# A change to a kernel

A Trainium2 kernel in raw Bass. Each change is traced through the code before it is run; then its result is given, and at the end why.

## The inputs

From the reference program:

~~~python
kernel_name = 'mk_recurrent_d2_jaxref_r8_e56ce1'
~~~

The reference program's inputs, by name, type and shape:

~~~text
L0_attn_x: float32 [4, 512, 128]
L0_attn_Wq: float32 [128, 128]
L0_attn_Wk: float32 [128, 128]
L0_attn_Wv: float32 [128, 128]
L0_attn_Wo: float32 [128, 128]
L0_attn_bo: float32 [128]
L0_attn_lambda_q1: float32 [8]
L0_attn_lambda_k1: float32 [8]
L0_attn_lambda_q2: float32 [8]
L0_attn_lambda_k2: float32 [8]
L0_attn_delta_gain: float32 [8]
L0_attn_cos_head_delta: float32 [8]
L0_attn_cos_logit_scale_raw: float32 []
L0_attn_subln_weight: float32 [16]
L0_ffn_Wqkv: float32 [384, 128]
L0_ffn_bqkv: float32 [384]
L0_ffn_Wo: float32 [128, 128]
L0_ffn_bo: float32 [128]
L0_ffn_g1: float32 [128]
L0_ffn_be1: float32 [128]
L0_ffn_g2: float32 [128]
L0_ffn_be2: float32 [128]
L0_ffn_Wg: float32 [8, 128]
L0_ffn_W1: float32 [8, 128, 512]
L0_ffn_b1: float32 [8, 512]
L0_ffn_W2: float32 [8, 512, 128]
L0_ffn_b2: float32 [8, 128]
L1_attn_in_proj_w: float32 [4, 512, 128]
L1_attn_conv_w: float32 [4, 256, 4]
L1_attn_conv_b: float32 [4, 256]
L1_attn_x_proj_w: float32 [4, 40, 256]
L1_attn_dt_proj_w: float32 [4, 256, 8]
L1_attn_dt_proj_b: float32 [4, 256]
L1_attn_A_log: float32 [4, 256, 16]
L1_attn_D: float32 [4, 256]
L1_attn_out_proj_w: float32 [4, 128, 256]
L1_ffn_router_w: float32 [8, 128]
L1_ffn_rg: float32 [8, 128, 512]
L1_ffn_ru: float32 [8, 128, 512]
L1_ffn_rd: float32 [8, 512, 128]
L1_ffn_sg: float32 [128, 1024]
L1_ffn_su: float32 [128, 1024]
L1_ffn_sd: float32 [1024, 128]
~~~

## The kernel

This version passes the check below. Parts that the changes do not touch are left out, as marked.

~~~python
import concourse.bass as bass
from concourse import mybir
from contextlib import ExitStack
fp32 = mybir.dt.float32
bf16 = mybir.dt.bfloat16
u32 = mybir.dt.uint32
ALU = mybir.AluOpType
ACT = mybir.ActivationFunctionType
AX = mybir.AxisListType
P = 128
B, N, D = 4, 512, 128
T = B * N
# ... lines 13 to 17 left out
    def __init__(self, engine, semaphore, start=0):
        self.engine, self.semaphore, self.done = engine, semaphore, start
    def __call__(self, instruction, then=None):
# ... lines 21 to 32 left out
def build_stages(nc, A, out):
    keep = ExitStack()
    with keep:
        def sb(stack, name, shape, dtype=fp32):
            return stack.enter_context(nc.sbuf_tensor(name, shape, dtype))
# ... lines 38 to 56 left out
        with keep0:
# ... lines 58 to 90 left out
            with st1:
# ... lines 92 to 137 left out
                with nc.Block() as block:
# ... lines 139 to 321 left out
                    def _(pool):
# ... lines 323 to 356 left out
                        for v in range(16):
                            weigh_values(v)
                            if v in (4, 6, 9, 12):
                                take_low_q((4, 6, 9, 12).index(v))
                    @block.scalar
                    def _(act):
# ... lines 363 to 390 left out
                        def norm_y(b):
                            act.wait_ge(s_yf, b + 1)
                            for t in range(4 * b, 4 * b + 4):
                                last = nc.scalar.activation(Y1[:, t, :], Y1[:, t, :], ACT.Identity, bias=off[:, t:t + 1], scale=rstd[:, t:t + 1])
# ... lines 395 to 544 left out
            with st2:
# ... lines 546 to 580 left out
                sem = lambda name: st2.enter_context(nc.semaphore(name))
# ... lines 582 to 597 left out
                with nc.Block() as block:
                    @block.sync
                    def _(sp):
# ... lines 601 to 626 left out
                        def turn(q, more):
                            for k in range(PER):
                                if more or k + AHEAD < PER:
# ... lines 630 to 634 left out
                                if k in (4, 5) and more:
# ... lines 636 to 645 left out
                    def _(pool):
# ... lines 647 to 682 left out
                        def turn(q, more):
                            for k in range(PER):
                                if k == PER // 2 and more:
                                    next_head(q, 0)
                                if more or k + AHEAD < PER:
                                    pool.wait_ge(s_dn, blk(q, k + 1))
                                    gather_weights(q, q * PER + (k + AHEAD), k % 2, k + AHEAD)
                            if more:
# ... lines 691 to 695 left out
                    def _(pe):
# ... lines 697 to 738 left out
                        def weigh(q, u, pair):
# ... lines 740 to 744 left out
                            for m in range(2):
                                for s in range(2):
                                    j = 2 * s + m
                                    mb = 2 * pair + m
                                    last = nc.tensor.matmul(bank_pv[32 * j:32 * j + 32, :], vh[i][:, 4 * b + mb, :], ex[:, u % 2, mb, s, :],
                                                            start=(pair == 0), stop=(pair == 1), tile_position=(0, 32 * j), skip_group_check=True)
# ... lines 751 to 937 left out
            with st3:
# ... lines 939 to 955 left out
                sem = lambda name: st3.enter_context(nc.semaphore(name))
# ... lines 957 to 963 left out
                with nc.Block() as block:
# ... lines 965 to 983 left out
                    def _(act):
                        def normed(b, dst, src, r, o, turn):
                            act.wait_ge(s_fac, 4 * turn + b + 1)
                            for t in range(4 * b, 4 * b + 4):
                                last = nc.scalar.activation(dst[:, t, :], src[:, t, :], ACT.Identity, bias=o[:, t:t + 1], scale=r[:, t:t + 1])
# ... lines 989 to 1100 left out
        with st4:
# ... lines 1102 to 1145 left out
            sem = lambda name: st4.enter_context(nc.semaphore(name))
# ... lines 1147 to 1157 left out
            with nc.Block() as block:
                @block.sync
                def _(sp):
# ... lines 1161 to 1198 left out
                    def turn(q, more):
                        for i in range(2):
                            if more:
# ... lines 1202 to 1260 left out
                def _(pe):
                    for s in (s_gu, s_od, s_tp, s_gu8, s_ed):
                        pe.sem_inc(s, LEAD)
                    mm = nc.tensor.matmul
                    pe.wait_ge(s_wr, 16 * 2)
                    for t in range(NT):
                        last = mm(r_bank[:, NE * t:NE * t + NE], XT[:, t // 4, P * (t % 4):P * (t % 4) + P], w_r[:, :], start=True, stop=True)
                    last.then_inc(s_lg4, 1)
                    pe.wait_ge(s_w4, 16 * 3)
                    def shared(c, fs):
                        for f in fs:
                            pe.wait_ge(s_hd, at(c, 8, f - 1))
                            mm(g_bank[f % 2][:, :], w_sg[:, P * f:P * f + P], XT[:, bass.ds(c, 1), :], start=True, stop=True)
                            mm(u_bank[f % 2][:, :], w_su[:, P * f:P * f + P], XT[:, bass.ds(c, 1), :], start=True, stop=True).then_inc(s_gu, 1)
                    def shared_down(c):
                        pe.wait_ge(s_hd, at(c, 8, 8))
                        pe.wait_ge(s_oc, at(c, 1, 0))
                        for t in range(4):
                            for f in range(8):
                                last = mm(o_bank[:, t, :], hid[:, 0, f, P * t:P * t + P], w_sd[:, f, :], start=(f == 0), stop=(f == 7))
# ... lines 1281 to 1284 left out
                    mm(x_bank[:, 0:P], below[:, :], sel[:, :, :].rearrange("p t e -> p (t e)"), start=True, stop=False)
                    mm(x_bank[:, 0:P], ones[:, :], cum[0][:, 0:NT, :].rearrange("p t e -> p (t e)"), start=False, stop=True).then_inc(s_rk, 1)
# ... lines 1287 to 1302 left out
                    def gate_up(q, i, f):
# ... lines 1304 to 1307 left out
                        mm(g_bank[f % 2][:, 0:CAP], w_rg[i][:, P * f:P * f + P], xgT[:, i, :], start=True, stop=True)
                        mm(u_bank[f % 2][:, 0:CAP], w_ru[i][:, P * f:P * f + P], xgT[:, i, :], start=True, stop=True).then_inc(s_gu8, 1)
                    def experts(q, more):
                        for i in range(2):
# ... lines 1312 to 1315 left out
                            elif more:
# ... lines 1317 to 1321 left out
                            elif more:
# ... lines 1323 to 1325 left out
                            for k in range(3):
                                r = min(P, CAP - P * k)
                                for f in range(4):
                                    last = mm(e_bank[0:r, k, :], hid[:, i, f, P * k:P * k + r], w_rd[i][:, f, :], start=(f == 0), stop=(f == 3))
# ... lines 1330 to 1336 left out
                def _(act):
# ... lines 1338 to 1367 left out
                    def experts(q, more):
                        for i in range(2):
# ... lines 1370 to 1373 left out
                            elif more:
# ... lines 1375 to 1379 left out
                            elif more:
# ... lines 1381 to 1453 left out
                        link(TT(cand[:, :, :], oh[i][:, :, :], kept[:, :, :], ALU.mult))
                        link(nc.vector.tensor_reduce(cols[:, 8 + i, :], cand[:, :, :], AX.X, ALU.add))
                    link(TT(share[:, :, :], cols[:, 3:5, :], cols[:, 8:10, :], ALU.mult))
                    dve.wait_ge(s_id, 32)
                    link(nc.vector.tensor_scalar(home[:, :], starts[:, :], lane[:, 0:1], None, ALU.add))
                    link(nc.vector.tensor_scalar(XR[:, :, D], home[:, :], -1.0, TOP, ALU.mult, ALU.add))
                    link(nc.vector.tensor_copy(XR[:, :, D + 1], share[:, 0, :]), s_rows)
                    with dve.Fori(1, 4) as c:
                        for f in range(8):
                            hidden(c, f)
                    with dve.Fori(0, 4) as q:
                        for i in range(2):
                            n = lambda per, k: at(q, 2 * per, i * per + k)
                            def take_homes():
                                dve.wait_ge(s_xg[i], q * 48 + 48)
                                dve.wait_ge(s_home, n(1, -1))
                                nc.vector.tensor_copy(part_of[:, i, :], xg[i][:, :, D + 1])
                                nc.vector.tensor_scalar(to_f[:, i, :], xg[i][:, :, D], -1.0, TOP, ALU.mult, ALU.add).then_inc(s_turned4, 1)
                                dve.wait_ge(s_turned4, q * 2 + (i + 1))
                                nc.vector.tensor_copy(to_u[i][:, :], to_f[:, i, :]).then_inc(s_to, 1)
                            for f in range(4):
                                if f == 2:
                                    take_homes()
                                dve.wait_ge(s_si8, n(4, f + 1))
                                if f == 0:
                                    dve.wait_ge(s_ed, n(1, -1))
                                TT(hid[:, i, f, 0:CAP], sil[:, f % 2, 0:CAP], u_bank[f % 2][:, 0:CAP], ALU.mult).then_inc(s_hd8, 1)
        keepx.close()
        st5 = ExitStack()
        with st5:
            UN = 32
            DR, HR, MR, GROUPS = 8, 8, 12, 4
            y_bank = [st5.enter_context(nc.psum_tensor(f"y_bank{i}", [P, 512], fp32)) for i in range(2)]
            dbx = [st5.enter_context(nc.psum_tensor(f"dbx{i}", [P, 512], fp32)) for i in range(3)]
            slots = st5.enter_context(nc.psum_tensor("slots", [P, 3, 512], fp32))
            slot = [slots[:, i, :] for i in range(3)]
            x_slot = [slot[1], slot[0]]
# ... lines 1491 to 1497 stand in the diff
            d_all = sb(st5, "d_all", [P, 4, 2])
            d_cur = sb(st5, "d_cur", [P, 2])
            d_diag = eo4[:, 0, 0:2, :]
            a_all = sb(st5, "a_all", [P, 4, UN])
            a_cur = sb(st5, "a_cur", [P, UN])
            fold = sb(st5, "fold_sb", [P, 32])
            dtr = sb(st5, "dtr", [P, 2, 8, 512])
            scaled = sb(st5, "scaled", [P, 3, 4, 8, 4, 32])
            Cc = sb(st5, "Cc", [P, 4, 512])
            BT = sb(st5, "BT", [P, 2, 4, 16])
            xc = sb(st5, "xc", [P, 2, 2, 512])
            du = sb(st5, "du", [P, 2, 512])
# ... lines 1510 to 1516 stand in the diff
            spread = hcm[:, MR - 1, :].rearrange("p (j c) -> p j c", c=P)
            back = dtr[:, 1, :, :].rearrange("p (i a) (t d) -> p i (a t) d", i=2, d=D)
            sem = lambda name: st5.enter_context(nc.semaphore(name))
            s_cst, s_wpre, s_wpost, s_wz, s_zero = map(sem, ("consts5", "pre_weights", "post_weights", "z_weights", "w_dt_cleared"))
            s_xi, s_z, s_xp, s_btp, s_dtp, s_dup, s_op = map(sem, ("xi_in_psum", "z_in_psum", "xproj_in_psum", "bT_in_psum", "dt_in_psum", "duT_in_psum", "out_in_psum"))
            s_xc, s_zs, s_dbc, s_dut, s_bt, s_ab, s_ln, s_out = map(sem, ("xc_ready", "zs_ready", "dbc_ready", "duT_ready", "bT_ready", "abs_and_exp_ready", "softplus_log", "x_of_layer"))
            s_ac, s_dd = map(sem, ("a_negated_and_of_layer", "d_diag_ready"))
            s_dt, s_dtc, s_dun, s_yv = map(sem, ("dt_in_psum_ready", "dt_copied", "du_ready", "yv_ready"))
            s_k = [sem(f"scaled_by_b{k}") for k in range(GROUPS)]
            s_bx, s_dec, s_sc, s_hc, s_ys, s_fm = map(sem, ("dbx_in_psum", "decay_ready", "scan_done", "hc_ready", "y_started", "hcm_folded"))
            s_bst, s_dst, s_cb = sem("bc_stored"), sem("dt_stored"), [sem(f"c_spread{k}") for k in range(GROUPS)]
            s_dtr = [sem(f"dt_spread{i}") for i in range(2)]
            s_gz, s_fin, s_turn, s_dsp, s_dcp = map(sem, ("ones_ready5", "mixture_steps", "turns_taken", "first_dt_spread", "first_dtr_ready"))
            s_gath = sem("shares_loaded")
            s_g6, s_t6, s_r6, s_x6 = map(sem, ("gate_ready", "s_by_token", "x_steps", "x_loaded"))
            s_o6 = sem("out_stored")
            x_last = dtr[:, 0, 0:4, :].rearrange("p a (t d) -> p (a t) d", d=D)
            turn_slot = (1, 0, 1, 0)
            units = [(p // 8, p % 8) for p in range(UN)]
            buffer_of = lambda l, n, k: (4 * (4 * l + n) + k) % 3
            ring_of = lambda l, b, p: (UN * (4 * l + b) + p) % MR
            at = lambda l, n, per, k: l * (4 * per) + (per * n + k)
            by_parity = lambda l, n, per: l * (2 * per) + per * (n // 2 + 1)
            def wait(engine, semaphore, value):
                if not (isinstance(value, int) and value <= 0):
                    engine.wait_ge(semaphore, value)
            bank_of = [p % 3 for p in range(6)] + [0, 1] + [p % 3 for p in range(24)]
            freed_by = lambda p: max([q for q in range(p) if bank_of[q] == bank_of[p]] + [q - UN for q in range(UN) if bank_of[q] == bank_of[p]])
            first = lambda l, b: isinstance(l, int) and l == 0 and b == 0
            layer = lambda l, n: l + 1 if n >= 4 else l
            more = lambda l, n: not (l == 3 and n >= 4)
            hc_after = [p // 2 * 2 + 2 for p in range(UN)]
            with nc.Block() as block:
                @block.sync
                def _(sp):
                    def turn(semaphore, value):
                        if not (isinstance(value, int) and value <= 0):
# ... lines 1554 to 1559 left out
                    def load_pre(l):
# ... lines 1561 to 1563 left out
                        for r, columns in ((0, slice(0, P)), (64, slice(P, 2 * P))):
                            sp.dma_start(w_dt[r:r + 8, columns], one(A["w_dt"])[:, :, columns].rearrange("o p e -> p (o e)")).then_inc(s_wpre, 16)
                        for r, h in ((40, 0), (72, 1)):
                            sp.dma_start(w_dt[r:r + 1, P * h:P * h + P].rearrange("o (h p) -> o h p", p=P), one(A["pre_cols"])[:, :, 2 + h:3 + h].rearrange("o p h -> o h p"), allow_slow_non_contiguous=True).then_inc(s_wpre, 16)
# ... lines 1568 to 1570 left out
                    def store_bc(l, n):
                        turn(s_dbc, at(l, n, 1, 1))
                        sp.dma_start(bc_dram[n % 2], dbc[8:40, :]).then_inc(s_bst, 16)
# ... lines 1574 to 1589 left out
                    def step(l, b):
# ... lines 1591 to 1593 left out
                        if not more(l, b + 1):
# ... lines 1595 to 1604 left out
                        if b == 2 and l < 3:
                            turn(s_dtp, at(l, 3, 2, 2))
# ... lines 1607 to 1644 left out
                def _(pool):
                    nc.gpsimd.memset(w_dt[:, :], 0.0).then_inc(s_zero, 1)
# ... lines 1647 to 1652 left out
                    def scale_by_b(l, n, k, x):
                        j, kk = x % 4, x // 4
                        if x % 8 == 0:
                            wait(pool, s_bx, at(l, n - 1, UN, 8 * k + 16))
                            pool.wait_ge(s_bt, at(l, n, 1, 1))
                            pool.wait_ge(s_dut, at(l, n, 1, 1))
                        nc.gpsimd.tensor_scalar(scaled[:, buffer_of(l, n, k), kk, :, j, :], duT[:, n % 2, kk, :].rearrange("p (g c) -> p g c", c=32),
                                                BT[:, n % 2, kk, 4 * k + j:4 * k + j + 1], 1.0, ALU.mult, ALU.mult).then_inc(s_k[k], 1)
# ... lines 1661 to 1671 left out
                    def step(l, b):
                        for p in range(1, UN, 2):
                            weigh(l, b, p)
                            if first(l, b) and p in (1, 3):
                                for x in range(4 * p - 4, 4 * p + 4):
                                    scale_by_b(l, b, 1, x)
                            elif first(l, b) and p in (5, 7):
                                for x in range(2 * p - 10, 2 * p - 6):
                                    scale_by_b(l, b, 2, x)
                            elif p in own_scales and not first(l, b):
                                k, some = own_scales[p]
                                for x in some:
                                    scale_by_b(l, b, k, x)
                            if p >= 23 and more(l, b + 1):
                                k, some = (1, (p - 23, p - 22)) if p < 31 else (2, (0, 1))
                                for x in some:
                                    scale_by_b(l, b + 1, k, x)
                    pool.wait_ge(s_bt, 1)
                    pool.wait_ge(s_dut, 1)
                    for x in range(10, 16):
                        scale_by_b(0, 0, 0, x)
# ... lines 1693 to 1698 left out
                def _(pe):
                    mm = nc.tensor.matmul
                    def xi(l, n, h, taps, dst=x_slot):
                        if taps[0] == 0:
                            if h == 1:
                                if layer(l, n) == 0:
                                    pe.wait_ge(s_wc, 16)
                                else:
                                    pe.wait_ge(s_win, 128 + 16 * layer(l, n))
                                if n >= 4:
                                    pe.wait_ge(s_out, at(l, n - 4, 1, 1))
                                else:
                                    wait(pe, s_out, at(l, n, 1, 1) - 4)
                                if dst is x_slot and not first(l, n):
                                    wait(pe, s_dtc, at(l, n - 1, 1, 2))
                            elif dst is x_slot:
                                wait(pe, s_dut, at(l, n, 1, 0))
                                wait(pe, s_k[0], at(l, n, 16, -8))
                        for d in taps:
                            last = mm(dst[h][:, d:512], w_tap[:, 3 - d, P * h:P * h + P], XT[:, n % 4, 0:512 - d], start=(d == 0), stop=(d == 3))
                        if taps[-1] == 3:
                            last.then_inc(s_xi, 1)
                    def z(l, n, h):
                        wait(pe, s_wz, layer(l, n) * 16)
                        pe.wait_ge(s_dut, at(l, n, 1, 1))
                        if h == 1:
                            pe.wait_ge(s_k[0], at(l, n, 16, 16))
                            wait(pe, s_out, at(l, n, 1, -1))
                        elif not first(l, n) and more(l, n + 1):
                            pe.wait_ge(s_xc, at(l, n + 1, 2, 1))
                        e = 256 + P * h
                        mm(slot[2 * h][:, :], w_in[:, e:e + P], XT[:, n % 4, :], start=True, stop=True).then_inc(s_z, 1)
                    def x_proj(l, n, h):
                        if h == 0:
                            if not first(l, n):
                                pe.wait_ge(s_zs, at(l, n - 1, 1, 1))
                            pe.wait_ge(s_xc, at(l, n, 2, 2))
                            pe.wait_ge(s_wpre, layer(l, n) * 112 + 112)
                        last = mm(slot[2][0:73, :], w_xp[:, h, :], xc[:, n % 2, h, :], start=(h == 0), stop=(h == 1))
                        if h == 1:
                            last.then_inc(s_xp, 1)
                    def turn_b(l, n):
                        pe.wait_ge(s_dbc, at(l, n, 1, 1))
                        for kk in range(4):
                            last = nc.tensor.transpose(slot[2][:, 40 * kk:40 * kk + 40], dbc[0:40, P * kk:P * kk + P], ident[0:40, 0:40])
                        last.then_inc(s_btp, 1)
# ... lines 1745 to 1751 stand in the diff
                            wait(pe, s_out, at(l, n - 1, 1, 0))
                        else:
                            pe.wait_ge(s_dtc, at(l, n, 1, 2))
                        pe.wait_ge(s_dun, at(l, n, 2, 2))
                        for q in range(4):
                            kk = 2 * i + q // 2
                            last = nc.tensor.transpose(slot[1 + i][:, P * q:P * q + P], du[:, q % 2, P * kk:P * kk + P], ident[:, :])
                        last.then_inc(s_dup, 1)
                    def out_proj(l, b, h):
                        if h == 0:
                            if more(l, b + 2):
                                pe.wait_ge(s_bt, at(l, b, 1, 3))
                            elif b == 2:
                                pe.wait_ge(s_zs, at(l, 3, 1, 1))
                            wait(pe, s_out, at(l, b, 1, 0))
                            pe.wait_ge(s_yv, at(l, b, 2, 2))
                            pe.wait_ge(s_wpost, l * 16 + (0 if b < 0 else 16))
                        last = mm(slot[2][:, :], w_out[:, h, :], zs[:, b % 2, h, :], start=(h == 0), stop=(h == 1))
                        if h == 1:
                            last.then_inc(s_op, 1)
                    def input_of(l, b, p):
                        k, g = units[p]
                        if g == 0:
                            pe.wait_ge(s_k[k], at(l, b, 16, 16))
                        if first(l, b) and p == 0:
                            pe.wait_ge(s_dcp, 8)
                        wait(pe, s_sc, at(l, b, UN, freed_by(p) + 1))
                        for kk in range(4):
                            last = nc.tensor.transpose(dbx[bank_of[p]][:, P * kk:P * kk + P], scaled[:, buffer_of(l, b, k), kk, g, :, :].rearrange("p j c -> p (j c)"), ident[:, :])
                        last.then_inc(s_bx, 1)
                    def start_y(l, b, h):
                        if h == 0:
                            pe.wait_ge(s_dd, l * 2 + 2)
                        wait(pe, s_yv, at(l, b, 2, h - 1))
                        for q in range(4):
                            c = slice(32 * q, 32 * q + 32)
                            last = mm(y_bank[h][c, :], d_diag[:, h, c], xc[:, b % 2, h, :], start=True, stop=False, tile_position=(0, 32 * q), skip_group_check=True)
                        last.then_inc(s_ys, 1)
                    def fold_quad(l, b, k, h):
                        p = 8 * k + 4 * h
                        pe.wait_ge(s_hc, at(l, b, UN, p + 4))
                        for q in range(4):
                            last = mm(y_bank[h][32 * q:32 * q + 32, :], fold[:, :], hcm[:, ring_of(l, b, p + q), :], start=False, stop=(k == 3), tile_position=(0, 32 * q), skip_group_check=True)
                        last.then_inc(s_fm, 1)
                    def step(l, b):
                        n = b + 1
                        for v in range(UN):
                            input_of(l, b, v)
                            if first(l, b) and v == 2:
                                xi(0, 1, 0, (2, 3), y_bank)
                                for h in (1, 0):
                                    z(0, 0, h)
                            late = 2 if first(l, b) else 0
                            if more(l, n):
                                if v == (3 if late else 0):
                                    for h in range(2):
                                        x_proj(l, n, h)
                                if v == 4 + late:
                                    dt_proj(l, n)
                                if v == (8 if late else 6):
                                    turn_b(l, n)
                                if v in (16, 18):
                                    turn_du(l, n, (v - 16) // 2)
                                if v == 29:
# ... lines 1816 to 1825 stand in the diff
                                if v == 6:
                                    fold_quad(l, b - 1, 3, 1)
                                if v in (11, 12):
                                    out_proj(l, b - 1, v - 11)
                            if v in (9, 10):
                                start_y(l, b, v - 9)
                            if v == 12:
                                fold_quad(l, b, 0, 0)
                            if v == 14:
                                fold_quad(l, b, 0, 1)
                            if v == 18:
                                fold_quad(l, b, 1, 0)
                            if v == 22:
                                fold_quad(l, b, 1, 1)
                            if v == 25:
                                fold_quad(l, b, 2, 0)
                            if v == 30:
                                fold_quad(l, b, 2, 1)
                            if l == 3 and b == 3 and v in (3, 6, 24):
                                turn_out((3, 6, 24).index(v))
                    def turn_out(b):
                        pe.wait_ge(s_out, at(3, b, 1, 1))
                        if b < 2:
                            pe.wait_ge(s_zs, at(3, 3, 1, 1))
                        else:
                            pe.wait_ge(s_r6, 2 * b - 3)
                        for t in range(4):
                            last = nc.tensor.transpose(slot[turn_slot[b]][:, P * t:P * t + P], XT[:, b, P * t:P * t + P], ident[:, :])
                        last.then_inc(s_t6, 1)
                    every = (0, 1, 2, 3)
                    for h in (1, 0):
                        xi(0, 0, h, every)
                    for h in range(2):
                        x_proj(0, 0, h)
                    turn_b(0, 0)
                    dt_proj(0, 0)
                    xi(0, 1, 1, every, y_bank)
                    xi(0, 1, 0, (0, 1), y_bank)
                    for h in range(2):
                        turn_du(0, 0, h)
                    pe.wait_ge(s_cst, 64)
                    for g in range(8):
                        pe.wait_ge(s_dtc, g // 4 + 1)
                        wait(pe, s_dcp, g - 2)
                        mm(dbx[g % 3][:, :], spread[:, g % 4, :], dt[:, g // 4, :], start=True, stop=True).then_inc(s_dsp, 1)
                    for b in range(4):
                        step(0, b)
                    for l in range(1, 4):
                        for b in range(4):
                            step(l, b)
                    fold_quad(3, 3, 3, 0)
                    fold_quad(3, 3, 3, 1)
                    for h in range(2):
                        out_proj(3, 3, h)
                    turn_out(3)
                @block.scalar
                def _(act):
                    def silu_xi(l, n, src=x_slot):
                        act.wait_ge(s_wpre, layer(l, n) * 112 + 112)
                        wait(act, s_ys, at(l, n - 1, 2, 0))
                        for h in (1, 0):
                            act.wait_ge(s_xi, at(l, n, 2, 2 - h))
                            nc.scalar.activation(xc[:, n % 2, h, :], src[h][:, :], ACT.Silu, bias=pre_cols[:, h:h + 1]).then_inc(s_xc, 1)
                    def silu_z(l, b):
                        wait(act, s_op, at(l, b, 1, -1))
                        act.wait_ge(s_z, at(l, b, 2, 2))
                        nc.scalar.activation(zs[:, b % 2, :, :], slots[:, 0:3:2, :], ACT.Silu).then_inc(s_zs, 1)
                    def copy_dbc(l, n):
# ... lines 1894 to 1900 stand in the diff
                        nc.scalar.activation(duT[:, n % 2, :, :].rearrange("p k c -> p (k c)"), slots[:, 1:3, :].rearrange("p i c -> p (i c)"), ACT.Copy).then_inc(s_dut, 1)
                    def copy_bt(l, n):
                        wait(act, s_k[2], at(l, n - 1, 16, 0))
                        act.wait_ge(s_btp, at(l, n, 1, 1))
                        nc.scalar.activation(BT[:, n % 2, :, :], slot[2][:, 0:160].rearrange("p (k c) -> p k c", c=40)[:, :, 8:24], ACT.Copy).then_inc(s_bt, 1)
                    def abs_dt(l, n):
                        wait(act, s_dst, at(l, n - 1, 16, 0))
                        act.wait_ge(s_dtp, at(l, n, 2, 2))
                        nc.scalar.activation(dt[:, :, :], slots[:, 0:2, :], ACT.Abs).then_inc(s_ab, 1)
                    def copy_dt(l, n):
                        act.wait_ge(s_dun, at(l, n, 2, 2))
                        nc.scalar.activation(dt[:, :, :], slots[:, 0:2, :], ACT.Copy).then_inc(s_dtc, 1)
                    def copy_first_dt(h):
                        act.wait_ge(s_dun, h + 1)
                        nc.scalar.activation(dt[:, h, :], slot[h][:, :], ACT.Copy).then_inc(s_dtc, 1)
                    def exp_dt(l, n):
                        act.wait_ge(s_ab, at(l, n, 2, 1))
                        nc.scalar.activation(dt[:, :, :], dt[:, :, :], ACT.Exp, scale=-1.0).then_inc(s_ab, 1)
                    def log_dt(l, n):
                        act.wait_ge(s_ab, at(l, n, 2, 2))
                        nc.scalar.activation(dt[:, :, :], dt[:, :, :], ACT.Ln, bias=1.0).then_inc(s_ln, 1)
                    def copy_out(l, b):
                        act.wait_ge(s_op, at(l, b, 1, 1))
                        nc.scalar.activation(XT[:, b % 4, :], slot[2][:, :], ACT.Copy).then_inc(s_out, 1)
                    def scale_by_b(l, n, k, x):
                        j, kk = x % 4, x // 4
                        if x % 8 == 0:
                            wait(act, s_bx, at(l, n - 1, UN, 8 * k + 16))
                            act.wait_ge(s_bt, at(l, n, 1, 1))
                            act.wait_ge(s_dut, at(l, n, 1, 1))
                        nc.scalar.activation(scaled[:, buffer_of(l, n, k), kk, :, j, :], duT[:, n % 2, kk, :].rearrange("p (g c) -> p g c", c=32),
                                             ACT.Copy, scale=BT[:, n % 2, kk, 4 * k + j:4 * k + j + 1]).then_inc(s_k[k], 1)
                    def d_of_layer(l):
                        wait(act, s_ys, at(l, 0, 2, 0))
                        nc.scalar.activation(d_cur[:, :], d_all[:, bass.ds(l, 1), :].rearrange("p l h -> p (l h)"), ACT.Copy).then_inc(s_ac, 1)
                        act.wait_ge(s_ac, l * 2 + 4)
# ... lines 1937 to 1942 left out
                    def decay(l, b, p):
                        k, g = units[p]
                        if first(l, b):
                            act.wait_ge(s_dcp, g + 1)
                        elif p == 0:
                            act.wait_ge(s_dtr[b % 2], by_parity(l, b, 64) - 64 * (1 - b % 2))
                        wait(act, s_sc, at(l, b, UN, p - DR + 1))
                        nc.scalar.activation(dec[:, p % DR, :], dtr[:, b % 2, g, :], ACT.Exp, scale=a_cur[:, 4 * g + k:4 * g + k + 1]).then_inc(s_dec, 1)
                    def step(l, b):
                        n = b + 1
                        if b == 0 and not first(l, b):
                            a_of_layer(l)
                        for w in range(UN):
                            decay(l, b, w)
                            if w == 1 and not first(l, b):
                                if more(l, n):
                                    silu_xi(l, n)
                                silu_z(l, b)
                                act.preload_act_table_set("natural_log_exp_and_others")
                            if w == 5 and first(l, b):
                                silu_xi(0, 1, y_bank)
                                silu_z(0, 0)
                                act.wait_ge(s_fin, 4)
                                nc.scalar.activation(GATE[:, :, :], GATE[:, :, :], ACT.Silu).then_inc(s_g6, 1)
                                act.preload_act_table_set("natural_log_exp_and_others")
                            if b == 0 and w == 6:
                                d_of_layer(l)
                            if more(l, n):
                                if w == (6 if first(l, b) else 3):
                                    copy_dbc(l, n)
                                if w == (9 if first(l, b) else 7):
                                    copy_bt(l, n)
                                if w == 8:
                                    abs_dt(l, n)
                                if w == 9:
                                    exp_dt(l, n)
                                if w == 10:
                                    log_dt(l, n)
                                if w == 15:
                                    copy_dt(l, n)
                                if w == 21:
                                    copy_dut(l, n)
                                if w >= 28:
                                    scale_by_b(l, n, 1, w - 20)
                            if w == 16 and not first(l, b):
                                copy_out(l, b - 1)
                            if w in (2, 4) and not first(l, b):
                                for x in (w + 10, w + 11):
                                    scale_by_b(l, b, 1, x)
                            if w in own_scales:
                                k, x = own_scales[w]
                                scale_by_b(l, b, k, x)
                                scale_by_b(l, b, k, x + 1)
                    own_scales = {5: (2, 8), 6: (2, 10), 11: (2, 12), 12: (2, 14), 13: (3, 0), 14: (3, 2), 16: (3, 4), 17: (3, 6), 19: (3, 8), 20: (3, 10), 22: (3, 12), 23: (3, 14)}
                    silu_xi(0, 0)
                    act.preload_act_table_set("natural_log_exp_and_others")
                    copy_dbc(0, 0)
                    copy_bt(0, 0)
                    abs_dt(0, 0)
                    exp_dt(0, 0)
                    log_dt(0, 0)
                    for h in range(2):
                        copy_first_dt(h)
                    act.wait_ge(s_cst, 64)
                    flat = a_all[:, :, :].rearrange("p l u -> p (l u)")
                    nc.scalar.activation(flat, flat, ACT.Exp).then_inc(s_ac, 1)
                    act.wait_ge(s_ac, 1)
                    nc.scalar.activation(flat, flat, ACT.Copy, scale=-1.0).then_inc(s_ac, 1)
                    act.wait_ge(s_ac, 2)
                    a_of_layer(0)
                    copy_dut(0, 0)
                    for x in range(10):
                        scale_by_b(0, 0, 0, x)
                    for b in range(4):
                        step(0, b)
                    for l in range(1, 4):
                        for b in range(4):
                            step(l, b)
                    copy_out(3, 3)
# ... lines 2022 to 2027 stand in the diff
                            dve.wait_ge(s_ln, at(l, n, 1, 1))
                        nc.vector.scalar_tensor_tensor(slot[h][:, :], slot[h][:, :], 0.0, dt[:, h, :], ALU.max, ALU.add).then_inc(s_dt, 1)
                    def make_du(l, n, h):
                        wait(dve, s_dup, at(l, n, 2, 0))
                        dve.wait_ge(s_dt, at(l, n, 2, h + 1))
                        dve.wait_ge(s_xc, at(l, n, 2, 2))
                        TT(du[:, h, :], slot[h][:, :], xc[:, n % 2, h, :], ALU.mult).then_inc(s_dun, 1)
                    def gate_y(l, b, h):
                        if h == 0:
                            dve.wait_ge(s_fm, at(l, b, 8, 8))
                            dve.wait_ge(s_zs, at(l, b, 1, 1))
                        TT(zs[:, b % 2, h, :], y_bank[h][:, :], zs[:, b % 2, h, :], ALU.mult).then_inc(s_yv, 1)
                    def mix(i, h):
                        dve.wait_ge(s_gath, 64)
                        if i == 1:
                            dve.wait_ge(s_fin, h + 1)
                        TT(GATE[:, 8 * h:8 * h + 8, :], GATE[:, 8 * h:8 * h + 8, :], back[:, i, 8 * h:8 * h + 8, :], ALU.add).then_inc(s_fin, 1)
                    def scale_by_b(l, n, kk):
                        if kk == 0:
                            wait(dve, s_bx, at(l, n - 1, UN, 16))
                            dve.wait_ge(s_bt, at(l, n, 1, 1))
                            dve.wait_ge(s_dut, at(l, n, 1, 1))
                        columns = 256 * (kk % 2)
                        TT(scaled[:, buffer_of(l, n, 0), kk, :, :, :],
                           slot[1 + kk // 2][:, columns:columns + 256].rearrange("p (g c) -> p g c", c=32).unsqueeze(2).broadcast_to([P, 8, 4, 32]),
                           BT[:, n % 2, kk, 0:4].unsqueeze(1).unsqueeze(3).broadcast_to([P, 8, 4, 32]), ALU.mult).then_inc(s_k[0], 4)
                    def scan(l, b, p):
                        k, g = units[p]
                        dve.wait_ge(s_dec, at(l, b, UN, p + 1))
                        dve.wait_ge(s_bx, at(l, b, UN, p + 1))
                        wait(dve, s_hc, at(l, b, UN, hc_after[p - HR] if p >= HR else hc_after[p - HR + UN] - UN))
                        nc.vector.tensor_tensor_scan(hs[:, p % HR, :], dec[:, p % DR, :], dbx[bank_of[p]][:, :], 0.0, ALU.mult, ALU.add).then_inc(s_sc, 1)
                    def step(l, b):
# ... lines 2061 to 2068 stand in the diff
                                gate_out((9, 14, 29).index(u))
                            if u in (9, 10) and more(l, n):
                                make_dt(l, n, u - 9)
                            if u in (10, 11) and more(l, n):
                                make_du(l, n, u - 10)
                    def gate_out(b):
                        tl = slice(4 * b, 4 * b + 4)
                        dve.wait_ge(s_t6, b + 1)
                        dve.wait_ge(s_g6, 1)
                        TT(GATE[:, tl, :], slot[turn_slot[b]].rearrange("p (t d) -> p t d", d=D), GATE[:, tl, :], ALU.mult).then_inc(s_r6, 1)
                        dve.wait_ge(s_r6, 2 * b + 1)
                        dve.wait_ge(s_x6, 16)
                        TT(x_last[:, tl, :], x_last[:, tl, :], GATE[:, tl, :], ALU.add).then_inc(s_r6, 1)
                    for h in range(2):
                        make_dt(0, 0, h)
                        make_du(0, 0, h)
                    for i in range(2):
                        for h in range(2):
                            mix(i, h)
                    for g in range(8):
                        dve.wait_ge(s_dsp, g + 1)
                        nc.vector.tensor_copy(dtr[:, 0, g, :], dbx[g % 3][:, :]).then_inc(s_dcp, 1)
                    for b in range(4):
                        step(0, b)
                    for l in range(1, 4):
                        for b in range(4):
                            step(l, b)
                    for h in range(2):
                        gate_y(3, 3, h)
                    gate_out(3)
def laid_out(i):
    import numpy as np
    f = lambda name: np.asarray(i[name])
    row = lambda name: np.ascontiguousarray(f(name).reshape(-1))
    t2 = lambda a: np.ascontiguousarray(np.swapaxes(a, -1, -2))
    L = 4
    wrap = lambda a, n=1: np.concatenate([a, a[:n]], 0)
    part = np.arange(128)
    spread = np.stack([(np.arange(128)[:, None] == 32 * j + part[None] % 32) for j in range(4)], 1).astype(np.float32)
    a = {
# ... lines 2109 to 2122 left out
        "w_dt": wrap(t2(f("L1_attn_dt_proj_w"))),
# ... lines 2124 to 2146 left out
~~~

## The check

Each version is built for the chip and then run in the instruction-level simulator with its race detector on. The run must end, and the outputs must be finite and agree with the reference within bounds. A version can fail by a data race, a semaphore race, a deadlock, NaN or inf, wrong values, a read of memory that it has not written, or a refusal by the build. The simulator fills memory that was never written with NaN and refuses most reads of bytes that still belong to an earlier tile.

## Change 1, to the kernel above

~~~diff
--- before.py
+++ after.py
@@ -1491,7 +1491,7 @@
             dt_dram = nc.dram_tensor("dt_turn", [2, 256, 512], fp32).ap()
             bc_dram = nc.dram_tensor("bc_turn", [2, 32, 512], fp32).ap()
             w_xp = sb(st5, "w_xp", [P, 2, 73])
-            w_dt = sb(st5, "w_dt", [73, 256])
+            w_dt = sb(st5, "w_dt", [P, 256])
             one_row = sb(st5, "one_row", [73, 1])
             pre_cols = sb(st5, "pre_cols", [P, 4])
             w_out = sb(st5, "w_out", [P, 2, D])
@@ -1510,7 +1510,7 @@
             zs = sb(st5, "zs", [P, 2, 2, 512])
             dt = sb(st5, "dt", [P, 2, 512])
             duT = sb(st5, "duT", [P, 2, 4, 256])
-            dbc = sb(st5, "dbc", [73, 512])
+            dbc = sb(st5, "dbc", [P, 512])
             dec = sb(st5, "decay", [P, DR, 512])
             hs = sb(st5, "hs", [P, HR, 512])
             hcm = sb(st5, "hcm", [P, MR, 512])
@@ -1745,7 +1745,7 @@
                     def dt_proj(l, n):
                         pe.wait_ge(s_dbc, at(l, n, 1, 1))
                         mm(slot[0][:, :], w_dt[0:64, 0:P], dbc[0:64, :], start=True, stop=True, tile_position=(0, 0)).then_inc(s_dtp, 1)
-                        mm(slot[1][:, :], w_dt[64:73, P:2 * P], dbc[64:73, :], start=True, stop=True, tile_position=(64, 0)).then_inc(s_dtp, 1)
+                        mm(slot[1][:, :], w_dt[64:P, P:2 * P], dbc[64:P, :], start=True, stop=True, tile_position=(64, 0)).then_inc(s_dtp, 1)
                     def turn_du(l, n, i):
                         if i == 1:
                             pe.wait_ge(s_bt, at(l, n, 1, 1))
@@ -1816,10 +1816,10 @@
                                     for h in (1, 0):
                                         z(l, n, h)
                             if more(l, n + 1):
-                                if v in (17, 19, 20, 22):
-                                    xi(l, n + 1, 1, ((17, 19, 20, 22).index(v),))
-                                if v in (24, 25, 26, 27):
-                                    xi(l, n + 1, 0, ((24, 25, 26, 27).index(v),))
+                                if v in (17, 19, 20, 21):
+                                    xi(l, n + 1, 1, ((17, 19, 20, 21).index(v),))
+                                if v in (23, 24, 25, 26):
+                                    xi(l, n + 1, 0, (v - 23,))
                             if not first(l, b):
                                 if v == 1:
                                     fold_quad(l, b - 1, 3, 0)
@@ -1894,7 +1894,7 @@
                         wait(act, s_bst, at(l, n, 16, 0))
                         act.wait_ge(s_gz, 1)
                         act.wait_ge(s_xp, at(l, n, 1, 1))
-                        nc.scalar.activation(dbc[:, :], slot[2][0:73, :], ACT.Identity, bias=one_row[:, 0:1]).then_inc(s_dbc, 1)
+                        nc.scalar.activation(dbc[0:73, :], slot[2][0:73, :], ACT.Identity, bias=one_row[:, 0:1]).then_inc(s_dbc, 1)
                     def copy_dut(l, n):
                         wait(act, s_k[2], at(l, n - 1, 16, 0))
                         act.wait_ge(s_dup, at(l, n, 2, 2))
@@ -1980,7 +1980,7 @@
                                     log_dt(l, n)
                                 if w == 15:
                                     copy_dt(l, n)
-                                if w == 21:
+                                if w == 19:
                                     copy_dut(l, n)
                                 if w >= 28:
                                     scale_by_b(l, n, 1, w - 20)
@@ -2022,6 +2022,7 @@
                 @block.vector
                 def _(dve):
                     TT = nc.vector.tensor_tensor
+                    nc.vector.memset(dbc[64:P, :], 0.0)
                     TT(one_row[:, :], ident[0:73, 40:41], ident[0:73, 72:73], ALU.add).then_inc(s_gz, 1)
                     def make_dt(l, n, h):
                         if h == 0:
@@ -2061,8 +2062,8 @@
                         n = b + 1
                         for u in range(UN):
                             scan(l, b, u)
-                            if u in (20, 22, 24, 26) and more(l, n):
-                                scale_by_b(l, n, (u - 20) // 2)
+                            if u in (17, 19, 21, 23) and more(l, n):
+                                scale_by_b(l, n, (u - 17) // 2)
                             if u in (7, 8) and not first(l, b):
                                 gate_y(l, b - 1, u - 7)
                             if l == 3 and b == 3 and u in (9, 14, 29):
~~~

### Trace

1. The hunks, in order.
- H1: `w_dt` grows from [73, 256] to [128, 256] in SBUF.
- H2: `dbc` grows from [73, 512] to [128, 512].
- H3: the second matmul of `dt_proj` contracts over partitions 64:128 of `w_dt` and `dbc` instead of 64:73; output `slot[1]`, semaphore `s_dtp`.
- H4: PE steps of `xi(l, n + 1, ...)`: h=1 at v = 17, 19, 20, 21 (last was 22), into `x_slot[1]` = `slot[0]`; h=0 at v = 23..26 (was 24..27), into `x_slot[0]` = `slot[1]`.
- H5: `copy_dbc` writes `dbc[0:73, :]` instead of `dbc[:, :]`.
- H6: ACT `copy_dut` moves from w = 21 to w = 19; `duT`, `slots[:, 1:3]`, `s_dut`.
- H7: new DVE `memset(dbc[64:P, :], 0.0)`, with no increment, ahead of the `one_row` TT that raises `s_gz`.
- H8: DVE `scale_by_b` moves from u = 20, 22, 24, 26 to u = 17, 19, 21, 23; `scaled`, `slot[1]`, `slot[2]`, `BT`, `s_k[0]`.

2. H1, H2, H5, shapes. Row lengths stay 1024 and 2048 bytes per partition, so there is no growth. `dbc[0:73, :]` matches `slot[2][0:73, :]` and the 73 rows of `one_row`.

3. H3, values and legality. Pool's `memset(w_dt[:, :], 0.0)` now clears all 128 rows; `load_pre` fills rows 64:72 and row 72 of columns P:2P. Rows 73:128 of both operands are zero, so the added products are 0·0 and the sum is unchanged. Both operands start at partition 64, matching `tile_position=(64, 0)`, and span 64 rows; the other row tile writes another bank, `slot[0]`.

4. H7, ordering. The memset writes rows 64:128 of `dbc`. ACT's `copy_dbc(0, 0)` overwrites rows 64:73, and PE's `dt_proj(0, 0)` reads rows 64:128. The chain: memset, then TT `.then_inc(s_gz, 1)`, ACT `wait_ge(s_gz, 1)`, activation raising `s_dbc`, PE `wait_ge(s_dbc, 1)`. Does the TT's increment cover the memset? The Trainium skill's page "PSUM — Partial Sum Buffer" states that VectorE's queue is strict FIFO and that an engine-attached increment fires at completion of its instruction. Its VectorE page warns that a following DVE op can read the writer's tail stale without a semaphore; that concerns a read at the start of the next op. The TT reads `ident`, not `dbc`, and the consumers wait for its completion. Neither page says outright that the memset's bytes have landed by then, so a small doubt stays. The memset is DVE's first instruction of the block, on bytes that earlier stages used; the block boundary's guarantees are not printed.

5. H6 and H8, cycles of waits. Take l=1, b=1, n=2. DVE after scan 17 runs `scale_by_b(kk=0)` and waits `s_dut >= at(1,2,1,1)` = 7. ACT raises that at w=19, after `decay(19)`, which waits `s_sc >= at(l,b,32,12)`: scan 11, done. `copy_dut` waits `s_dup >= at(1,2,2,2)` = 14, raised by `turn_du` at PE v=18. Before it `input_of(18)` waits for scan `freed_by(18)`. `bank_of[18]` = 10 % 3 = 1 and `bank_of[15]` = 7 % 3 = 1, so scan 15, ahead of u=17. Other PE waits up to v=18:
- `input_of(16)` needs `s_k[2]` complete for b: ACT at w = 5, 6, 11, 12, plus Pool's share.
- `turn_du(0)` at v=16 waits `s_out` from `copy_out(l, b - 2)`, the previous step, and `s_dun` from u=11.
- `xi` h=1 tap 0 at v=17 waits `s_dtc`, from `copy_dt` at w=15.
- `turn_du(1)` at v=18 precedes `fold_quad(l, b, 1, 0)` in the step.
None needs scan 18. ACT's own scales up to w=19 wait `s_bx >= at(l,b-1,32,8k+16)`; k=3 gives `input_of(7)` of b. `copy_out` at w=16 waits `out_proj` at v=12. Pool's `own_scales` table is left out; its printed waits need `s_bx`, `s_bt`, `s_dut` of batch b and `weigh` on early scans.

6. PE after v=18. `fold_quad(l,b,1,0)` waits `s_hc >= +12`, which needs scans to 11. At v=23 `xi` h=0 tap 0 waits `s_dut >= at(l,n+1,1,0)` = 7 and `s_k[0] >= at(l,n+1,16,-8)` = 64+48-8 = 104, the base 96 plus two increments of 4: kk=0 and kk=1, at u=17 and u=19. Scan 19 needs `input_of(19)` and `decay(19)`, both earlier. `fold_quad(l,b,1,1)` at v=22 needs scans to 15. PE can stall at v=23 without holding DVE short of u=19, so no cycle forms. `z` at v=29 waits all 16 (u=23), which needs `input_of(23)`, issued before the v=23 `xi`.

7. First and last trips. At l=0, b=0, `late` shifts only v = 3, 6, 8 and w = 6, 9; `s_dut >= 2` follows as in step 5. DVE's wait `s_bx >= at(0,0,32,16)` = 16 is met by scan 17's own wait of 18. At l=3, b=2, `more(3,4)` is false, so no `xi` runs, while the copies for n=3 do. At l=3, b=3 all moved items drop out.

8. H8, data hazards. kk=0,1 read `slot[1]`, kk=2,3 read `slot[2]`; `s_dut` orders them after `turn_du`'s writes and after ACT's read in `copy_dut`. `slot[1]` is next written by `xi` h=0, behind `s_k[0]` of step 6. `slot[2]` is next written by `z` h=1, behind `at(l,n,16,16)`. Can ACT's `copy_out` read of `slot[2]` collide? It sits at w=16, ahead of `copy_dut` on ACT. The ordering of `copy_out` against `turn_du(1)` rests on unchanged lines, partly left out. The target `scaled[buffer_of(l,n,0)]`, index 4(4l+n) % 3, was last used by group k=1 of batch b, index 4(4l+b)+1, read by `input_of(8..15)`; the wait `s_bx >= +16` covers exactly those.

9. H6, data hazards. `duT[:, n % 2]` was last read by the scales of batch n-2. The wait `s_k[2] >= at(l,n-1,16,0)` counts that batch's k=2 group, and k=1 and k=3 were consumed by PE before `s_dup`. Within step b ACT's scales of batch b read the other parity. Pool's scales for b+1 carry their own `s_dut` wait.

10. H4, h=1. Tap 0 with its waits stays at v=17; only tap 3 and `s_xi` come one step sooner. `s_xi` keeps its order, h=1 then h=0, and `v - 23` gives taps 0..3 with `start` on tap 0. Each accumulation group has its bank to itself. Semaphore totals per step are unchanged and every producer keeps its order; `s_k[0]` in the loop has DVE alone as source.

11. Weighing. No cycle, value change or illegal operand was found. The riskiest new access is the memset of `dbc[64:P, :]`, ordered against ACT's write and PE's read only through the next instruction's increment; the closing line is `act.wait_ge(s_gz, 1)`. If that order is not accepted, a data race on `dbc` comes first. The forecast is a pass.

Verdict before the run: it passes the check (chance of passing: 66 in 100).

### Result

The version passed the check.

## Why change 1 passed

A near version failed with a data race:

~~~text
PsumBankConflict: PSUM bank conflict (core 0): DVE READ(slots) and the earlier Activation READ(slots) both use PSUM bank 6, partitions 0-31, and nothing orders them: the earlier instruction is Activation instruction #633 and engine DVE is only synchronized with Activation instructions through #622.
Prior Instruction I-12834 : ACT Activation wait:S[duT_in_psum]>=4 out=[dt.float32@duT_set+1024:[[2048, 128], [1, 1024]]] in=[dt.float32@slots_set+512:[[1536, 128], [1, 1024]], 0, 1, 0] func=ActivationFunctionType.Copy  update:S[duT_ready]++1
[cut]
~~~

From that version to this one:

~~~diff
--- before.py
+++ after.py
@@ -1981,5 +1981,5 @@
                                 if w == 15:
                                     copy_dt(l, n)
-                                if w == 21:
+                                if w == 19:
                                     copy_dut(l, n)
                                 if w >= 28:
@@ -2048,5 +2048,5 @@
                             wait(dve, s_bx, at(l, n - 1, UN, 16))
                             dve.wait_ge(s_bt, at(l, n, 1, 1))
-                            dve.wait_ge(s_dup, at(l, n, 2, 2))
+                            dve.wait_ge(s_dut, at(l, n, 1, 1))
                         columns = 256 * (kk % 2)
                         TT(scaled[:, buffer_of(l, n, 0), kk, :, :, :],
~~~

The most exposed place is DVE's `scale_by_b`. Its TT reads `slot[1]` (kk=0,1) and `slot[2]` (kk=2,3) in PSUM, and ACT's `copy_dut` reads `slots[:, 1:3, :]`, the same two banks. The change moves the TT from u=20 to u=17. The line that keeps it right is `dve.wait_ge(s_dut, at(l, n, 1, 1))`, met only when that copy completes; the kernel before the change had it too.

The rule comes from the Trainium skill's page "PSUM — Partial Sum Buffer": two engines on one bank and quadrant at once collide, a read against a read included. The message applies the same rule.

The near version waited on `s_dup >= at(l, n, 2, 2)` instead. That orders DVE after PE's transposes, not after ACT's copy, which waits on the same count, so both reads are free to overlap. The message names I-12834 waiting `duT_in_psum>=4`, which is `at(0, 1, 2, 2)` = 4: `copy_dut(0, 1)`, reading 1024 elements from offset 512 of `slots`, that is `slot[1]` and `slot[2]`. The DVE read is likely the kk=0 TT for n=1; its line is cut. The position w=19 or w=21 does not create the order; at w=19 `s_dut` comes sooner, and that copy needs scans only up to 15, so no cycle forms. The pass settles nothing about the chip.

The trace in hindsight. Step 8 decided it: it named `s_dut` as ordering DVE's reads of `slot[1]` and `slot[2]` after ACT's read in `copy_dut`, the wait the near version lacked. Steps 5 and 6 closed the cycles; the counts 7, 14, 104 and scan 15 recount correctly. One bullet of step 5 is false: in `turn_du` the `s_out` wait stands under `if i == 1`, so it belongs to `turn_du(1)` at v=18, and `at(l, n - 1, 1, 0)` = 4l + b counts through `copy_out(l, b - 1)`, at w=16 of the same step; `turn_du(0)` waits `s_dtc` from w=15 instead. No cycle follows, since that copy waits only `out_proj` at v=12, ahead of v=18. The "only" of step 7 is too narrow: at l=0, b=0 ACT's `silu_xi` and `silu_z` also stand at w=5 instead of w=1.

Step 11 ranked the memset of `dbc[64:P, :]` as riskiest; the result settles that the checker accepts the order through `s_gz` and the block boundary, the doubts of step 4. On the chip this is not run. Step 5 rested on Pool's left-out `own_scales` table, and step 4 on the unprinted block boundary. Step 8 wrongly called the lines that order `copy_out` against `turn_du(1)` partly left out: the listing and the diff together print `turn_du` whole, and its `s_out` wait puts `copy_out`'s read of `slot[2]` before `turn_du(1)`'s write.

To carry over. When a PSUM read on DVE is moved earlier, check that it is ordered against any ACT read of the same bank and quadrant, directly or through another engine; a wait on the PE write that filled it does not do this by itself when the ACT read waits on that same write. Then check that the ACT read needs no DVE work queued behind the moved wait.
